# A change to a kernel

A Trainium2 kernel in raw Bass. Each change is traced through the code before it is run; then its result is given, and at the end why.

## The inputs

From the reference program:

~~~python
kernel_name = 'mk_xattn_ffn_d1_seqx_r8_c86f24'
~~~

The reference program's inputs, by name, type and shape:

~~~text
x: float32 [16, 128, 256]
ctx_1024: float32 [16, 128, 128]
fside_BxSx2_0: float32 [16, 128, 2]
L0_xattn_Wq: float32 [256, 256]
L0_xattn_Wkv: float32 [128, 512]
L0_xattn_Wout: float32 [256, 256]
L0_xattn_bout: float32 [256]
L0_ffn_gate_w: float32 [256, 8]
L0_ffn_gate_b: float32 [8]
L0_ffn_w1: float32 [8, 256, 1024]
L0_ffn_b1: float32 [8, 1024]
L0_ffn_w2: float32 [8, 1024, 256]
L0_ffn_b2: float32 [8, 256]
~~~

## The kernel

This version passes the check below. Parts that the changes do not touch are left out, as marked.

~~~python
from contextlib import ExitStack
import math
import numpy as np
import concourse.bass as bass
from concourse import mybir
F32 = mybir.dt.float32
F16 = mybir.dt.float16
I32 = mybir.dt.int32
ALU = mybir.AluOpType
ACT = mybir.ActivationFunctionType
AX = mybir.AxisListType
P = 128
B = 16
D = 256
DC = D // P
CD = 128
H = 32
HD = D // H
SLOT = 32
ROWT = P // SLOT
HG = H // ROWT
UNITS = 8
UH = H // UNITS
VW = SLOT
HALF = UNITS // 2
FIRST = 4
NPB = 2
E = 8
F = 1024
FC = F // P
EPS = 1e-5
QS = 64.0
XS = 64.0
WS = 256.0
MROW = 3 * HD
EXP_SCALE = 1.0 / (QS * QS * math.sqrt(HD))
TWO_PI = 2.0 * math.pi
TILES = 2 * B + E - 1
RSQRT_OPS = 15
CHAIN2 = 11
RSQRT_MAGIC = float(0x5F3759DF)
def count(b, per, k=None):
    return b * per + (per if k is None else k)
def rsqrt(eng, var, y, t, ti, done, base):
    n = [0]
    def chain(ins):
        n[0] += 1
        ins.then_inc(done, 1)
        eng.wait_ge(done, base + n[0])
    chain(eng.tensor_scalar(t[:, 0], var, EPS, None, ALU.add))
    chain(eng.tensor_copy(t[:, 1], t[:, 0].bitcast(I32)))
# ... lines 52 to 59 left out
def build(nc, x, ctx_in, pos, wq, wkv, wout, bout, gate_w, gate_b, w1, b1, w2, b2, out):
    with ExitStack() as ctx:
        def sb(name, shape, dt):
            return ctx.enter_context(nc.sbuf_tensor(name, shape, dt))
        x1 = sb("x1", [P, B * D], F32)
        logits = sb("logits", [P, B, E], F32)
        w1h = sb("w1h", [P, E * DC * F], F16)
        w1l = sb("w1l", [P, E * DC * F], F16)
        w2h = sb("w2h", [P, E * FC * D], F16)
        w2l = sb("w2l", [P, E * FC * D], F16)
        ident = sb("ident", [P, P], F32)
        ident16 = sb("ident16", [P, P], F16)
        x2_dram = nc.dram_tensor("x2_dram", (B * P, 2 * D), F16, kind="Internal").ap()
        y_dram = nc.dram_tensor("y_dram", (2 * B * P + TILES * P, D), F32, kind="Internal").ap()
        attention(nc, x, ctx_in, pos, wq, wkv, wout, bout, gate_w, gate_b, w1, w2,
                  x1, logits, w1h, w1l, w2h, w2l, ident, ident16, x2_dram)
        experts(nc, b1, b2, out, x1, logits, w1h, w1l, w2h, w2l, ident, ident16, x2_dram, y_dram)
def attention(nc, x, ctx_in, pos, wq, wkv, wout, bout, gate_w, gate_b, w1, w2,
              x1, logits, w1h, w1l, w2h, w2l, ident, ident16, x2_dram):
    w1_chunks = w1.rearrange("e (k p) f -> (e k) p f", p=P)
    w2_chunks = w2.rearrange("e (h c p) d -> (e h) p c d", p=P, h=2)
    with ExitStack() as ctx:
        def sb(name, shape, dt):
            return ctx.enter_context(nc.sbuf_tensor(name, shape, dt))
        def bank(name, shape, dt):
            return ctx.enter_context(nc.psum_tensor(name, shape, dt))
        def sem(name):
            return ctx.enter_context(nc.semaphore(name))
# ... lines 88 to 125 left out
        x2 = sb("x2", [P, 2, 2 * D], F16)
# ... lines 127 to 137 left out
        tk_16 = s_bank[0][:, :].bitcast(F16)
        tq2_16 = s_bank[1][:, :].bitcast(F16)
        names = """consts_ready setup_v setup_a setup_p x_loaded x_rest_loaded pos_loaded small_loaded
        w1_loaded w2_loaded tables_ready slots_ready stats1_ready
        pe_xT pe_qk pe_v pe_tk pe_tq1 pe_tq2 pe_s pe_st pe_av pe_oT pe_attnT pe_out pe_x2T pe_gate
        act_xT act_qk act_v act_tk act_x1 act_hi act_exp act_o act_attnT act_x2hi act_x2T act_w
        dve_ws dve_max dve_m dve_tq1 dve_tq2 dve_rec dve_norm dve_x1 dve_bn dve_stats dve_gate
        dve_xhat pool_xb pool_mul pool_rope pool_lo dve_chain dve_x2 pool_x2lo pool_w""".split()
        sems = {n: sem(n) for n in names}
        (consts_ready, setup_v, setup_a, setup_p, x_loaded, x_rest_loaded, pos_loaded, small_loaded,
         w1_loaded, w2_loaded, tables_ready, slots_ready, stats1_ready,
         pe_xT, pe_qk, pe_v, pe_tk, pe_tq1, pe_tq2, pe_s, pe_st, pe_av, pe_oT, pe_attnT, pe_out, pe_x2T, pe_gate,
         act_xT, act_qk, act_v, act_tk, act_x1, act_hi, act_exp, act_o, act_attnT, act_x2hi, act_x2T, act_w,
         dve_ws, dve_max, dve_m, dve_tq1, dve_tq2, dve_rec, dve_norm, dve_x1, dve_bn, dve_stats, dve_gate,
         dve_xhat, pool_xb, pool_mul, pool_rope, pool_lo, dve_chain, dve_x2, pool_x2lo, pool_w) = [sems[n] for n in names]
        ctx_loaded = [sem(f"ctx_loaded{i}") for i in range(2)]
        x2_stored = [sem(f"x2_stored{i}") for i in range(2)]
        def paired(b, par):
            return 8 * b + (16 if par == 0 else 8)
        def run_steps(eng, step):
            for s in range(-2, 4):
                step(s, s % 2)
            with eng.Fori(2, B // 2 - 2) as pair:
                step(2 * pair, 0)
                step(2 * pair + 1, 1)
            for s in range(B - 4, B + 3):
                step(s, s % 2)
        def has(b):
            return not isinstance(b, int) or 0 <= b < B
        def peeled(s):
            return isinstance(s, int)
        block = ctx.enter_context(nc.Block())
        @block.sync
        def _(sp):
            sp.dma_start(pos_sb[:], pos.rearrange("b p c -> p b c")).then_inc(pos_loaded, 16)
            x1_by_batch = x1[:, :].rearrange("p (b d) -> p b d", b=B)
            x_by_batch = x.rearrange("b p d -> p b d")
            sp.dma_start(x1_by_batch[:, 0:FIRST], x_by_batch[:, 0:FIRST]).then_inc(x_loaded, 16)
            for i in range(2):
                sp.dma_start(ctx_sb[:, i, :], ctx_in[i]).then_inc(ctx_loaded[i], 16)
            sp.dma_start(wq_sb[:], wq.rearrange("(c p) n -> p c n", p=P)).then_inc(small_loaded, 16)
            sp.dma_start(wkv_sb[:], wkv).then_inc(small_loaded, 16)
            sp.dma_start(x1_by_batch[:, FIRST:B], x_by_batch[:, FIRST:B]).then_inc(x_rest_loaded, 16)
            wout_heads = wout.rearrange("(a i j d) n -> a j i d n", a=2, i=UH, d=HD)
            for u in range(UNITS):
                sp.dma_start(wout_sb[(u % HALF) * SLOT:(u % HALF + 1) * SLOT, u // HALF, :],
                             wout_heads[u % 2, u // 2]).then_inc(small_loaded, 16)
            sp.dma_start(gw_sb[:], gate_w.rearrange("(c p) n -> p c n", p=P)).then_inc(small_loaded, 16)
            sp.dma_start(bout_bc[:], bout.rearrange("(a d) -> a d", a=1).to_broadcast([P, D])).then_inc(small_loaded, 16)
            sp.dma_start(gb_bc[:], gate_b.rearrange("(a d) -> a d", a=1).to_broadcast([P, E])).then_inc(small_loaded, 16)
            def step(s, par):
                c = s + 4
                if has(c):
                    sp.wait_ge(pe_xT, count(s + 2, 1))
                    sp.dma_start(ctx_sb[:, par, :], ctx_in[c] if peeled(s) else ctx_in[bass.ds(c, 1)].rearrange("a p c -> (a p) c")).then_inc(ctx_loaded[par], 16)
                if has(s + 1):
                    if has(s):
                        sp.wait_ge(act_w, count(s, 2))
                        sp.wait_ge(pool_w, count(s, 2))
                    c = s + 1
                    one = w1_chunks[c] if peeled(s) else w1_chunks[bass.ds(c, 1)].rearrange("a p f -> (a p) f")
                    two = w2_chunks[c] if peeled(s) else w2_chunks[bass.ds(c, 1)].rearrange("a p c d -> (a p) c d")
                    sp.dma_start(w1_stage[:], one).then_inc(w1_loaded, 16)
                    sp.dma_start(w2_stage[:].rearrange("p (c d) -> p c d", d=D), two).then_inc(w2_loaded, 16)
                b = s - 2
                if has(b):
                    sp.wait_ge(pool_x2lo, count(b, 1))
                    sp.dma_start(x2_dram[bass.ds(b * P, P), :], x2[:, par, :]).then_inc(x2_stored[par], 16)
            run_steps(sp, step)
            for i in range(2):
                sp.wait_ge(x2_stored[i], 16 * (B // 2))
        @block.gpsimd
        def _(pool):
            pool.memset(ident[:], 0.0).then_inc(setup_p, 1)
            pool.wait_ge(setup_p, 1)
            pool.affine_select(out=ident[:], in_=ident[:], compare_op=ALU.not_equal, fill=1.0, base=0,
                               pattern=[[-1, P]], channel_multiplier=1).then_inc(setup_p, 1)
            pool.wait_ge(setup_p, 2)
            pool.tensor_copy(ident16[:], ident[:]).then_inc(consts_ready, 1)
            pool.memset(qx[0][:], 0.0)
            pool.memset(qx[1][:], 0.0)
# ... lines 219 to 221 left out
            pool.wait_ge(setup_p, 3)
            pool.memset(kx[:, :, MROW], QS).then_inc(slots_ready, 1)
            def alone():
                pool.wait_ge(consts_ready, 1)
            def add_bias(b):
                pool.wait_ge(dve_xhat, count(b, 1))
                alone()
                xb = x1[:, bass.ds(b * D, D)]
                pool.tensor_tensor(xb, xb, bout_bc[:], ALU.add).then_inc(pool_xb, 1)
            def step(s, par):
                b = s + 1
                if has(b):
                    pool.wait_ge(act_hi, count(b, 1))
                    q4 = qx[1 - par][:].rearrange("p h (k d) -> p h k d", d=HD)
                    k4 = kx[:].rearrange("p h (k d) -> p h k d", d=HD)
                    pool.tensor_tensor(q4[:, :, 2, :], qk[:, 0, :].rearrange("p (h d) -> p h d", d=HD), q4[:, :, 0, :],
                                       ALU.subtract)
                    pool.tensor_tensor(k4[:, :, 1, :], qk[:, 1, :].rearrange("p (h d) -> p h d", d=HD), k4[:, :, 0, :],
                                       ALU.subtract).then_inc(pool_lo, 1)
                if has(s):
                    pool.wait_ge(act_w, count(s, 2, 1))
                    alone()
                    pool.tensor_tensor(w1l[:, bass.ds(s * F, F)], w1_stage[:], w1h[:, bass.ds(s * F, F)],
                                       ALU.subtract).then_inc(pool_w, 1)
                    pool.wait_ge(act_w, count(s, 2))
                    alone()
                    pool.tensor_tensor(w2l[:, bass.ds(s * F, F)], w2_stage[:], w2h[:, bass.ds(s * F, F)],
                                       ALU.subtract).then_inc(pool_w, 1)
                b = s + 2
                if has(b):
                    pool.wait_ge(act_qk, count(b, 1))
                    if peeled(b) and b == 0:
                        pool.wait_ge(tables_ready, 1)
                    for i, (dst, table) in enumerate(((qks, sin8), (qk, cos8))):
                        for j in range(2):
                            tab = table[:, bass.ds(b * HD, HD)].rearrange("p (a d) -> p a d", a=1).to_broadcast([P, H, HD])
                            pool.tensor_tensor(dst[:, j, :].rearrange("p (h d) -> p h d", d=HD),
                                               qk[:, j, :].rearrange("p (h d) -> p h d", d=HD), tab, ALU.mult).then_inc(pool_mul, 1)
                    pool.wait_ge(pool_mul, count(b, 4))
                    pairs_c = qk[:].rearrange("p i (n e) -> p (i n) e", e=2)
                    pairs_s = qks[:].rearrange("p i (n e) -> p (i n) e", e=2)
                    pool.tensor_tensor(pairs_c[:, :, 0], pairs_c[:, :, 0], pairs_s[:, :, 1], ALU.add)
                    pool.tensor_tensor(pairs_c[:, :, 1], pairs_c[:, :, 1], pairs_s[:, :, 0], ALU.add).then_inc(pool_rope, 1)
                b = s - 2
                if has(b):
                    pool.wait_ge(act_x2hi, count(b, 1))
                    pool.tensor_tensor(x2[:, par, D:2 * D], x2f[:], x2[:, par, 0:D],
                                       ALU.subtract).then_inc(pool_x2lo, 1)
                if has(s + 2):
                    add_bias(s + 2)
# ... lines 272 to 282 left out
            def split_weights(s, k):
                stage, hi, ready = ((w1_stage, w1h, 1), (w2_stage, w2h, 2))[k]
                act.wait_ge(dve_ws, count(s, 2, ready))
                act.copy(hi[:, bass.ds(s * F, F)], stage[:]).then_inc(act_w, 1)
# ... lines 287 to 369 left out
            def chain(ins):
                n[0] += 1
                ins.then_inc(setup_v, 1)
                dve.wait_ge(setup_v, n[0])
# ... lines 374 to 406 left out
            def normalize(b):
                dve.tensor_scalar(xhat[:], x1[:, bass.ds(b * D, D)], mv1[:, bass.ds(b * 2, 1)], rs1[:, bass.ds(b, 1)],
                                  ALU.subtract, ALU.mult).then_inc(dve_xhat, 1)
# ... lines 410 to 503 left out
            def pack_T(dst, src, done):
                for g in range(HG):
                    last = pe.transpose(dst[:, g * P:(g + 1) * P],
                                        src[:, g * ROWT:(g + 1) * ROWT, :].rearrange("p h d -> p (h d)"), ident16[:])
                last.then_inc(done, 1)
# ... lines 509 to 630 left out
                    pe.wait_ge(dve_m, count(s, 1))
                    pack_T(tq2_16, qx[par], pe_tq2)
            run_steps(pe, step)
def experts(nc, b1, b2, out, x1, logits, w1h, w1l, w2h, w2l, ident, ident16, x2_dram, y_dram):
    with ExitStack() as ctx:
        def sb(name, shape, dt):
            return ctx.enter_context(nc.sbuf_tensor(name, shape, dt))
        def bank(name, shape, dt):
            return ctx.enter_context(nc.psum_tensor(name, shape, dt))
        def sem(name):
            return ctx.enter_context(nc.semaphore(name))
        LAP = 6
        KT = 16
# ... lines 644 to 648 left out
        iota_f = sb("iota_f", [P, P], F32)
        mark_i = sb("mark_i", [P, B], I32)
        marks = sb("marks", [P, 2, B], F32)
        pad_i = sb("pad_i", [P, TILES], I32)
        tile_first_i = sb("tile_first_i", [P, TILES], I32)
        tile_first = sb("tile_first", [P, TILES], F32)
        pad_rows = sb("pad_rows", [P, TILES], F32)
        b1_rows = sb("b1_rows", [E * FC, P], F32)
        b1T = sb("b1T", [P, E * FC], F32)
        b2_bc = sb("b2_bc", [P, E * D], F32)
# ... lines 659 to 666 left out
        top1 = sb("top1", [P, B], F32)
        top2 = sb("top2", [P, B], F32)
        norm = sb("norm", [P, B], F32)
        weight = [sb(f"weight{i}", [P, B], F32) for i in range(2)]
        slot_f = sb("slot_f", [P, 2, B], F32)
        slot_i = sb("slot_i", [P, 2, B], I32)
        place_i = sb("place_i", [P, 2, B], I32)
# ... lines 674 to 676 left out
        place_hot = sb("place_hot", [P, 2, B, P], F16)
# ... lines 678 to 688 left out
        slot_mark = sb("slot_mark", [P, TILES], F32)
        slot_token = sb("slot_token", [P, TILES], F32)
        slot_row = sb("slot_row", [P, TILES], F32)
        slot_pad = sb("slot_pad", [P, TILES], F32)
        token_ids = sb("token_ids", [P, TILES], I32)
        row_ids = sb("row_ids", [P, TILES], I32)
        spare = sb("spare", [P, 1], F32)
        tile_tokens = [sb(f"tile_tokens{i}", [P, 1], I32) for i in range(2)]
        tile_rows = [sb(f"tile_rows{i}", [P, 1], I32) for i in range(2)]
        xg = [sb(f"xg{i}", [P, 2 * D], F16) for i in range(2)]
        xgT = [sb(f"xgT{i}", [P, 2 * DC, P], F16) for i in range(2)]
        h = [sb(f"h{i}", [P, FC * P], F32) for i in range(2)]
        hh = [sb(f"hh{i}", [P, FC * P], F16) for i in range(2)]
        hl = [sb(f"hl{i}", [P, FC * P], F16) for i in range(2)]
        y = [sb(f"y{i}", [P, D], F32) for i in range(2)]
        QB = B // 4
        yq = [place_hot[:].rearrange("p k b q -> p (k b q)").bitcast(F32).rearrange("p (k b d) -> p k b d", k=2, b=QB),
              sb("yq1", [P, 2, QB, D], F32)]
        h_bank = [bank(f"h_bank{i}", [P, 512], F32) for i in range(4)]
        x_bank = bank("x_bank", [P, 1024], F16)
        y_bank = [bank(f"y_bank{i}", [P, 512], F32) for i in range(2)]
        r_bank = bank("r_bank", [P, 512], F32)
        names = """consts ranks_in loaded shifted exp_ready routed ranks_ready tile_eq_ready b1_ready
        tile_hot_ready place_hot_ready marks_in ids_ready pe_b1 table_ready pool_hot pool_tokens pool_rows
        pe_x pe_h pe_y dve_x dve_hi dve_lo dve_y act_h combined stored""".split()
        sems = {n: sem("e_" + n) for n in names}
        (consts, ranks_in, loaded, shifted, exp_ready, routed, ranks_ready, tile_eq_ready, b1_ready,
         tile_hot_ready, place_hot_ready, marks_in, ids_ready, pe_b1, table_ready, pool_hot, pool_tokens, pool_rows,
         pe_x, pe_h, pe_y, dve_x, dve_hi, dve_lo, dve_y, act_h, combined, stored) = [sems[n] for n in names]
        x_gathered = [sem(f"x_gathered{i}") for i in range(2)]
        y_scattered = [sem(f"y_scattered{i}") for i in range(2)]
        y_loaded = [sem(f"y_loaded{i}") for i in range(2)]
        CONSTS = 13
        def shared(i, par):
            return 8 * i + (16 if par == 0 else 8)
        def within(i):
            return not isinstance(i, int) or 0 <= i < TILES
        def run_tiles(eng, step, engine=None, table=None, most=0):
            def numbers(i, n):
                if table is None:
                    return [None] * n
                _, values = nc.values_load_multi_w_load_instructions(
                    table[0:1, bass.ds(i, n)], engines=[engine], min_val=0, max_val=most,
                    skip_runtime_bounds_check_because="the tables hold a count of experts, from 0 and cut at E-1, times a size")
                return list(values)
            at = [None] * 3 + numbers(0, LAP + 1)
            for i in range(-3, LAP):
                step(i, i % 2, at[i + 3:i + 5])
            with eng.Fori(1, (TILES - 3) // LAP) as lap:
                at = numbers(LAP * lap, LAP + 1)
                for i in range(LAP):
                    step(LAP * lap + i, i % 2, at[i:i + 2])
            at = numbers(TILES - 3, 4)
            for i in range(3):
                step(TILES - 3 + i, (TILES - 3 + i) % 2, at[i:i + 2])
        def bc(ap, shape, at):
            s = {1: "p (a n) -> p a n", 2: "p (n a) -> p n a"}[at]
            return ap.rearrange(s, a=1).to_broadcast(shape)
        block = ctx.enter_context(nc.Block())
        @block.sync
        def _(sp):
            sp.dma_start(b1_rows[:], b1.rearrange("e (c p) -> (e c) p", p=P)).then_inc(loaded, 16)
            sp.dma_start(b2_bc[:], b2.rearrange("(a e) d -> a (e d)", a=1).to_broadcast([P, E * D])).then_inc(loaded, 16)
            for i in range(2):
                sp.wait_ge(y_scattered[i], 16 * ((TILES + 1 - i) // 2))
            rows = y_dram[0:2 * B * P, :].rearrange("(k b p) d -> k p b d", k=2, p=P)
            for q in range(B // QB):
                if q >= 2:
                    sp.wait_ge(combined, (q - 1) * QB)
                for k in range(2):
                    sp.dma_start(yq[q % 2][:, k], rows[k, :, q * QB:(q + 1) * QB]).then_inc(y_loaded[q % 2], 16)
        @block.gpsimd
        def _(pool):
            pool.memset(ones[:], 1.0).then_inc(consts, 1)
            pool.iota(iota_i[:], pattern=[[1, P]], base=0, channel_multiplier=0).then_inc(consts, 1)
            pool.iota(mark_i[:], pattern=[[P, B]], base=1, channel_multiplier=1).then_inc(consts, 1)
            pool.iota(pad_i[:], pattern=[[P, TILES]], base=2 * B * P, channel_multiplier=1).then_inc(consts, 1)
            pool.iota(tile_first_i[:], pattern=[[P, TILES]], base=0, channel_multiplier=0).then_inc(consts, 1)
            pool.memset(lower[:], 1.0).then_inc(consts, 1)
            pool.wait_ge(consts, 6)
            pool.affine_select(out=below[:], in_=ones[:], compare_op=ALU.is_gt, fill=0.0, base=0,
                               pattern=[[1, P]], channel_multiplier=-1).then_inc(consts, 1)
            pool.affine_select(out=lower[:], in_=lower[:], compare_op=ALU.is_gt, fill=0.0, base=0,
                               pattern=[[1, E], [-1, E]], channel_multiplier=0).then_inc(consts, 1)
            pool.tensor_copy(iota_f[:], iota_i[:]).then_inc(consts, 1)
            pool.tensor_copy(iota_16[:], iota_i[:]).then_inc(consts, 1)
            pool.tensor_copy(pad_rows[:], pad_i[:]).then_inc(consts, 1)
            pool.tensor_copy(tile_first[:], tile_first_i[:]).then_inc(consts, 1)
            pool.tensor_copy(marks[:, 0, :], mark_i[:]).then_inc(consts, 1)
            pool.wait_ge(consts, CONSTS)
            pool.tensor_scalar(marks[:, 1, :], marks[:, 0, :], -1.0, None, ALU.mult).then_inc(pool_hot, 1)
            pool.wait_ge(pool_hot, 1)
            for k in range(2):
                pool.wait_ge(tile_eq_ready, k + 1)
                pool.tensor_tensor(tile_hot[:, k], tile_hot[:, k], bc(marks[:, k, :], [P, B, TILES], 2), ALU.mult).then_inc(tile_hot_ready, 1)
            def column(dst, ids, i, done):
                pool.wait_ge(consts, CONSTS)
                pool.tensor_copy(dst[:], ids[:, bass.ds(i, 1)]).then_inc(done, 1)
                pool.wait_ge(done, i + 1)
                if not isinstance(i, int):
                    pool.tensor_tensor(spare[:], ones[:, 0:1], ones[:, 0:1], ALU.mult)
            pool.wait_ge(ids_ready, 1)
            def step(i, par, _):
                if within(i + 3):
                    t = i + 3
                    tp = 1 - par
                    if not isinstance(i, int) or t >= 2:
                        pool.wait_ge(pe_x, t - 1)
                    column(tile_tokens[tp], token_ids, t, pool_tokens)
                    pool.indirect_dma_start(out=xg[tp][:], out_offset=None, in_=x2_dram,
                                            in_offset=bass.IndirectOffsetOnAxis(ap=tile_tokens[tp][:], axis=0)).then_inc(x_gathered[tp], 16)
                if within(i):
                    if not isinstance(i, int) or i >= 2:
                        pool.wait_ge(y_scattered[par], shared(i - 2, par))
                    pool.wait_ge(dve_y, i + 1)
                    column(tile_rows[par], row_ids, i, pool_rows)
                    pool.indirect_dma_start(out=y_dram, out_offset=bass.IndirectOffsetOnAxis(ap=tile_rows[par][:], axis=0),
                                            in_=y[par][:], in_offset=None).then_inc(y_scattered[par], 16)
            run_tiles(pool, step)
        @block.scalar
        def _(act):
            act.wait_ge(shifted, 1)
            act.activation(prob[:], prob[:], ACT.Exp).then_inc(exp_ready, 1)
            act.wait_ge(table_ready, 3)
            act.wait_ge(b1_ready, 1)
            def step(i, par, at):
                if not within(i + 1):
                    return
                t = i + 1
                for k in range(2):
                    act.wait_ge(pe_h, count(t, 2, k + 1))
                    if not isinstance(t, int) or t >= 2:
                        act.wait_ge(dve_lo, count(t - 2, 2, k + 1))
                    for c in range(4):
                        f = 4 * k + c
                        last = act.activation(h[1 - par][:, f * P:(f + 1) * P], h_bank[2 * (1 - par) + k][:, c * P:(c + 1) * P],
                                              ACT.Gelu_apprx_tanh, bias=b1T[:, bass.ds(at[1] + f, 1)], scale=1.0 / (XS * WS))
                    last.then_inc(act_h, 1)
            run_tiles(act, step, mybir.EngineType.Activation, b1_at, (E - 1) * FC)
            for b in range(B):
                act.wait_ge(combined, b + 1)
                act.dma_start(out[b], x1[:, b * D:(b + 1) * D]).then_inc(stored, 16)
            act.wait_ge(stored, 16 * B)
        @block.vector
        def _(dve):
            n = [0]
            def chain(ins):
                n[0] += 1
                ins.then_inc(routed, 1)
                dve.wait_ge(routed, n[0])
            full = [P, B, E]
            chain(dve.tensor_reduce(top[:], logits[:], AX.X, ALU.max))
            dve.tensor_tensor(prob[:], logits[:], bc(top[:], full, 2), ALU.subtract).then_inc(shifted, 1)
            dve.wait_ge(exp_ready, 1)
            chain(dve.tensor_reduce(norm[:], prob[:], AX.X, ALU.add))
            chain(dve.reciprocal(norm[:], norm[:]))
            chain(dve.tensor_tensor(prob[:], prob[:], bc(norm[:], full, 2), ALU.mult))
            dve.wait_ge(consts, CONSTS)
            experts_iota = iota_f[:, 0:E].rearrange("p (a e) -> p a e", a=1).to_broadcast(full)
            def best(p, value, mask):
# ... lines 849 to 856 left out
            dve.tensor_tensor(chosen[:], first[:], second[:], ALU.add).then_inc(ranks_in, 1)
            chain(dve.tensor_tensor(norm[:], top1[:], top2[:], ALU.add))
            chain(dve.reciprocal(norm[:], norm[:]))
            dve.tensor_tensor(weight[0][:], top1[:], norm[:], ALU.mult)
            chain(dve.tensor_tensor(weight[1][:], top2[:], norm[:], ALU.mult))
            dve.wait_ge(ranks_ready, 1)
            ranks = r_bank[:, 0:P].rearrange("p (b e) -> p b e", e=E)
            thresholds = iota_f[:, 0:KT].rearrange("p (a k) -> p a k", a=1).to_broadcast([P, E, KT])
# ... lines 865 to 882 left out
            for k in range(2):
                dve.tensor_tensor(tile_hot[:, k], columns, bc(tile_start[:, k, :], by_tile, 2), ALU.is_equal).then_inc(tile_eq_ready, 1)
            for k in range(2):
                for b in range(B):
                    dve.tensor_scalar(place_hot[:, k, b, :], iota_16[:], place[:, k, b:b + 1], None,
                                      ALU.is_equal).then_inc(place_hot_ready, 1)
            dve.wait_ge(pe_b1, 1)
            dve.tensor_copy(b1T[:], h_bank[0][:, 0:E * FC]).then_inc(b1_ready, 1)
            dve.wait_ge(marks_in, 1)
            chain(dve.tensor_copy(slot_mark[:], y_bank[1][:, 0:TILES]))
            dve.tensor_scalar(slot_row[:], slot_mark[:], 0.0, float(B * P), ALU.is_lt, ALU.mult)
            dve.scalar_tensor_tensor(slot_pad[:], slot_mark[:], 0.0, pad_rows[:], ALU.is_equal, ALU.mult)
            chain(dve.scalar_tensor_tensor(slot_token[:], slot_mark[:], -1.0, slot_mark[:], ALU.mult, ALU.max))
            chain(dve.tensor_scalar(slot_token[:], slot_token[:], 1.0, -1.0, ALU.max, ALU.add))
            dve.tensor_copy(token_ids[:], slot_token[:])
            chain(dve.tensor_tensor(slot_row[:], slot_row[:], slot_token[:], ALU.add))
            chain(dve.tensor_tensor(slot_row[:], slot_row[:], slot_pad[:], ALU.add))
            dve.tensor_copy(row_ids[:], slot_row[:]).then_inc(ids_ready, 1)
            chain(dve.tensor_tensor(ends[:], starts[:], tiles[:], ALU.add))
            chain(dve.tensor_tensor(past[:], ends[0:1, :].rearrange("p (a e) -> p a e", a=1).to_broadcast([1, TILES + 1, E]),
                                    iota_f[0:1, 0:TILES + 1].rearrange("p (t a) -> p t a", a=1).to_broadcast([1, TILES + 1, E]), ALU.is_le))
            chain(dve.tensor_reduce(tile_f[:], past[:], AX.X, ALU.add))
            for at, size in ((w_at, DC * F), (b1_at, FC), (b2_at, D)):
                dve.tensor_scalar(at[:], tile_f[:], float(E - 1), float(size), ALU.min, ALU.mult).then_inc(table_ready, 1)
            dve.wait_ge(loaded, 32)
            dve.wait_ge(table_ready, 3)
            def step(i, par, at):
                def split(t, tp, k):
                    half = slice(k * 512, (k + 1) * 512)
                    dve.wait_ge(act_h, count(t, 2, k + 1))
                    if k == 0 and (not isinstance(t, int) or t >= 2):
                        dve.wait_ge(pe_y, t - 1)
                    dve.tensor_scalar(hh[tp][:, half], h[tp][:, half], XS, None, ALU.mult).then_inc(dve_hi, 1)
                    dve.wait_ge(dve_hi, count(t, 2, k + 1))
                    dve.scalar_tensor_tensor(hl[tp][:, half], h[tp][:, half], XS, hh[tp][:, half],
                                             ALU.mult, ALU.subtract).then_inc(dve_lo, 1)
                if within(i):
                    split(i, par, 1)
                if within(i + 2):
                    t = i + 2
                    dve.wait_ge(pe_x, t + 1)
                    if not isinstance(t, int) or t >= 2:
                        dve.wait_ge(pe_h, count(t - 2, 2))
                    dve.tensor_copy(xgT[par][:], x_bank[:, 0:2 * D].rearrange("p (c t) -> p c t", t=P)).then_inc(dve_x, 1)
                if within(i + 1):
                    split(i + 1, 1 - par, 0)
                if within(i):
                    dve.wait_ge(pe_y, i + 1)
                    if not isinstance(i, int) or i >= 2:
                        dve.wait_ge(y_scattered[par], shared(i - 2, par))
                    dve.scalar_tensor_tensor(y[par][:], y_bank[par][:, 0:D], 1.0 / (XS * WS), b2_bc[:, bass.ds(at[0], D)],
                                             ALU.mult, ALU.add).then_inc(dve_y, 1)
            run_tiles(dve, step, mybir.EngineType.DVE, b2_at, (E - 1) * D)
            for b in range(B):
                q, j = divmod(b, QB)
                xb = x1[:, b * D:(b + 1) * D]
                if j == 0:
                    dve.wait_ge(y_loaded[q % 2], 32 * (q // 2 + 1))
                chain(dve.scalar_tensor_tensor(xb, yq[q % 2][:, 0, j], weight[0][:, b:b + 1], xb, ALU.mult, ALU.add))
                dve.scalar_tensor_tensor(xb, yq[q % 2][:, 1, j], weight[1][:, b:b + 1], xb, ALU.mult, ALU.add).then_inc(combined, 1)
        @block.tensor
        def _(pe):
            pe.wait_ge(loaded, 32)
            pe.transpose(h_bank[0][:, 0:E * FC], b1_rows[:], ident[0:E * FC, 0:E * FC]).then_inc(pe_b1, 1)
            pe.wait_ge(consts, CONSTS)
            pe.wait_ge(ranks_in, 1)
            flat = chosen[:].rearrange("p b e -> p (b e)")
            pe.matmul(r_bank[:, 0:P], below[:], flat, start=True, stop=False)
            for b in range(B - 1):
                after = bc(chosen[:, b, :], [P, B - 1 - b, E], 1)
                pe.matmul(r_bank[:, (b + 1) * E:P].rearrange("p (b e) -> p b e", e=E), ones[:], after, start=False, stop=(b == B - 2))
            for b in range(B):
                last = pe.matmul(r_bank[:, P:P + E], ones[:], chosen[:, b, :], start=(b == 0), stop=(b == B - 1))
            last.then_inc(ranks_ready, 1)
            for k in range(2):
                pe.wait_ge(tile_hot_ready, k + 1)
                for b in range(B):
                    pe.wait_ge(place_hot_ready, k * B + b + 1)
                    last = pe.matmul(y_bank[1][:, 0:TILES], place_hot[:, k, b, :], tile_hot[:, k, b, :],
                                     start=(k == 0 and b == 0), stop=(k == 1 and b == B - 1))
            last.then_inc(marks_in, 1)
            pe.wait_ge(ids_ready, 1)
            pe.wait_ge(b1_ready, 1)
            pe.wait_ge(table_ready, 3)
            def step(i, par, at):
                t, tp = i + 1, 1 - par
                if within(t):
                    pe.wait_ge(dve_x, t + 1)
                for f in range(FC):
                    k, c = divmod(f, 4)
                    if within(t):
                        if c == 0 and (not isinstance(t, int) or t >= 2):
                            pe.wait_ge(act_h, count(t - 2, 2, k + 1))
                        terms = [(w, x, d) for d in range(DC) for w, x in ((w1h, 0), (w1h, DC), (w1l, 0))]
                        for m, (w, x, d) in enumerate(terms):
                            last = pe.matmul(h_bank[2 * tp + k][:, c * P:(c + 1) * P],
                                             w[:, bass.ds(at[1] + (d * F + f * P), P)], xgT[tp][:, x + d, :],
                                             start=(m == 0), stop=(m == len(terms) - 1))
                        if c == 3:
                            last.then_inc(pe_h, 1)
                    if f == 3 and within(i + 2):
                        pe.wait_ge(x_gathered[par], shared(i + 2, par))
                        if not isinstance(i, int) or i + 2 >= 1:
                            pe.wait_ge(dve_x, i + 2)
                        for n in range(2 * DC):
                            last = pe.transpose(x_bank[:, n * P:(n + 1) * P], xg[par][:, n * P:(n + 1) * P], ident16[:])
                        last.then_inc(pe_x, 1)
                    if within(i):
                        if f == 0 and (not isinstance(i, int) or i >= 2):
                            pe.wait_ge(dve_y, i - 1)
                        if c == 0:
                            pe.wait_ge(dve_lo, count(i, 2, k + 1))
                        for m, (a, w) in enumerate(((hh, w2h), (hl, w2h), (hh, w2l))):
                            last = pe.matmul(y_bank[par][:, 0:D], a[par][:, f * P:(f + 1) * P],
                                             w[:, bass.ds(at[0] + f * D, D)],
                                             start=(f == 0 and m == 0), stop=(f == FC - 1 and m == 2))
                if within(i):
                    last.then_inc(pe_y, 1)
            run_tiles(pe, step, mybir.EngineType.PE, w_at, (E - 1) * DC * F)
_INS = ['x', 'ctx_1024', 'fside_BxSx2_0', 'L0_xattn_Wq', 'L0_xattn_Wkv', 'L0_xattn_Wout', 'L0_xattn_bout',
        'L0_ffn_gate_w', 'L0_ffn_gate_b', 'L0_ffn_w1', 'L0_ffn_b1', 'L0_ffn_w2', 'L0_ffn_b2']
_OUTS = [((16, 128, 256), 'float32')]
def kernel(**inputs):
# ... lines 1006 to 1011 left out
    for name in _INS:
        a = _np.ascontiguousarray(inputs[name])
        arrays[f"in_{name}_dram"] = a
        args.append(nc.dram_tensor(f"in_{name}_dram", a.shape, _mybir.dt.from_np(a.dtype), kind="ExternalInput").ap())
    for i, (shape, dtype) in enumerate(_OUTS):
        dt = _mybir.dt.from_np(_np.dtype(dtype))
        args.append(nc.dram_tensor(f"out_{i}_dram", shape, dt, kind="ExternalOutput").ap())
# ... lines 1019 to 1023 left out
~~~

## The check

Each version is built for the chip and then run in the instruction-level simulator with its race detector on. The run must end, and the outputs must be finite and agree with the reference within bounds. A version can fail by a data race, a semaphore race, a deadlock, NaN or inf, wrong values, a read of memory that it has not written, or a refusal by the build. The simulator fills memory that was never written with NaN and refuses most reads of bytes that still belong to an earlier tile.

## Change 1, to the kernel above

~~~diff
--- before.py
+++ after.py
@@ -35,6 +35,7 @@
 MROW = 3 * HD
 EXP_SCALE = 1.0 / (QS * QS * math.sqrt(HD))
 TWO_PI = 2.0 * math.pi
+ROW = D + 2
 TILES = 2 * B + E - 1
 RSQRT_OPS = 15
 CHAIN2 = 11
@@ -69,13 +70,13 @@
         w2l = sb("w2l", [P, E * FC * D], F16)
         ident = sb("ident", [P, P], F32)
         ident16 = sb("ident16", [P, P], F16)
-        x2_dram = nc.dram_tensor("x2_dram", (B * P, 2 * D), F16, kind="Internal").ap()
-        y_dram = nc.dram_tensor("y_dram", (2 * B * P + TILES * P, D), F32, kind="Internal").ap()
+        x2_dram = nc.dram_tensor("x2_dram", (B * P, ROW), I32, kind="Internal").ap()
+        sum_dram = nc.dram_tensor("sum_dram", (B * P + P, D), F32, kind="Internal").ap()
         attention(nc, x, ctx_in, pos, wq, wkv, wout, bout, gate_w, gate_b, w1, w2,
-                  x1, logits, w1h, w1l, w2h, w2l, ident, ident16, x2_dram)
-        experts(nc, b1, b2, out, x1, logits, w1h, w1l, w2h, w2l, ident, ident16, x2_dram, y_dram)
+                  x1, logits, w1h, w1l, w2h, w2l, ident, ident16, x2_dram, sum_dram)
+        experts(nc, b1, b2, out, x1, logits, w1h, w1l, w2h, w2l, ident, ident16, x2_dram, sum_dram)
 def attention(nc, x, ctx_in, pos, wq, wkv, wout, bout, gate_w, gate_b, w1, w2,
-              x1, logits, w1h, w1l, w2h, w2l, ident, ident16, x2_dram):
+              x1, logits, w1h, w1l, w2h, w2l, ident, ident16, x2_dram, sum_dram):
     w1_chunks = w1.rearrange("e (k p) f -> (e k) p f", p=P)
     w2_chunks = w2.rearrange("e (h c p) d -> (e h) p c d", p=P, h=2)
     with ExitStack() as ctx:
@@ -138,14 +139,14 @@
         tk_16 = s_bank[0][:, :].bitcast(F16)
         tq2_16 = s_bank[1][:, :].bitcast(F16)
         names = """consts_ready setup_v setup_a setup_p x_loaded x_rest_loaded pos_loaded small_loaded
-        w1_loaded w2_loaded tables_ready slots_ready stats1_ready
+        w1_loaded w2_loaded tables_ready slots_ready stats1_ready sum_stored
         pe_xT pe_qk pe_v pe_tk pe_tq1 pe_tq2 pe_s pe_st pe_av pe_oT pe_attnT pe_out pe_x2T pe_gate
         act_xT act_qk act_v act_tk act_x1 act_hi act_exp act_o act_attnT act_x2hi act_x2T act_w
         dve_ws dve_max dve_m dve_tq1 dve_tq2 dve_rec dve_norm dve_x1 dve_bn dve_stats dve_gate
         dve_xhat pool_xb pool_mul pool_rope pool_lo dve_chain dve_x2 pool_x2lo pool_w""".split()
         sems = {n: sem(n) for n in names}
         (consts_ready, setup_v, setup_a, setup_p, x_loaded, x_rest_loaded, pos_loaded, small_loaded,
-         w1_loaded, w2_loaded, tables_ready, slots_ready, stats1_ready,
+         w1_loaded, w2_loaded, tables_ready, slots_ready, stats1_ready, sum_stored,
          pe_xT, pe_qk, pe_v, pe_tk, pe_tq1, pe_tq2, pe_s, pe_st, pe_av, pe_oT, pe_attnT, pe_out, pe_x2T, pe_gate,
          act_xT, act_qk, act_v, act_tk, act_x1, act_hi, act_exp, act_o, act_attnT, act_x2hi, act_x2T, act_w,
          dve_ws, dve_max, dve_m, dve_tq1, dve_tq2, dve_rec, dve_norm, dve_x1, dve_bn, dve_stats, dve_gate,
@@ -202,10 +203,14 @@
                 b = s - 2
                 if has(b):
                     sp.wait_ge(pool_x2lo, count(b, 1))
-                    sp.dma_start(x2_dram[bass.ds(b * P, P), :], x2[:, par, :]).then_inc(x2_stored[par], 16)
+                    sp.dma_start(x2_dram[bass.ds(b * P, P), 0:D], x2[:, par, :].bitcast(I32)).then_inc(x2_stored[par], 16)
+                    sp.wait_ge(act_x1, count(b, 1))
+                    sp.dma_start(sum_dram[bass.ds(b * P, P), :], x1[:, bass.ds(b * D, D)]).then_inc(sum_stored, 16)
             run_steps(sp, step)
+            sp.dma_start(sum_dram[B * P:(B + 1) * P, :], x1[:, 0:D]).then_inc(sum_stored, 16)
             for i in range(2):
                 sp.wait_ge(x2_stored[i], 16 * (B // 2))
+            sp.wait_ge(sum_stored, 16 * (B + 1))
         @block.gpsimd
         def _(pool):
             pool.memset(ident[:], 0.0).then_inc(setup_p, 1)
@@ -631,7 +636,7 @@
                     pe.wait_ge(dve_m, count(s, 1))
                     pack_T(tq2_16, qx[par], pe_tq2)
             run_steps(pe, step)
-def experts(nc, b1, b2, out, x1, logits, w1h, w1l, w2h, w2l, ident, ident16, x2_dram, y_dram):
+def experts(nc, b1, b2, out, x1, logits, w1h, w1l, w2h, w2l, ident, ident16, x2_dram, sum_dram):
     with ExitStack() as ctx:
         def sb(name, shape, dt):
             return ctx.enter_context(nc.sbuf_tensor(name, shape, dt))
@@ -649,10 +654,10 @@
         iota_f = sb("iota_f", [P, P], F32)
         mark_i = sb("mark_i", [P, B], I32)
         marks = sb("marks", [P, 2, B], F32)
-        pad_i = sb("pad_i", [P, TILES], I32)
+        pad_i = sb("pad_i", [P, 1], I32)
         tile_first_i = sb("tile_first_i", [P, TILES], I32)
         tile_first = sb("tile_first", [P, TILES], F32)
-        pad_rows = sb("pad_rows", [P, TILES], F32)
+        pad_row = sb("pad_row", [P, 1], F32)
         b1_rows = sb("b1_rows", [E * FC, P], F32)
         b1T = sb("b1T", [P, E * FC], F32)
         b2_bc = sb("b2_bc", [P, E * D], F32)
@@ -667,7 +672,7 @@
         top1 = sb("top1", [P, B], F32)
         top2 = sb("top2", [P, B], F32)
         norm = sb("norm", [P, B], F32)
-        weight = [sb(f"weight{i}", [P, B], F32) for i in range(2)]
+        weights = sb("weights", [P, B, 2], F32)
         slot_f = sb("slot_f", [P, 2, B], F32)
         slot_i = sb("slot_i", [P, 2, B], I32)
         place_i = sb("place_i", [P, 2, B], I32)
@@ -690,34 +695,32 @@
         slot_token = sb("slot_token", [P, TILES], F32)
         slot_row = sb("slot_row", [P, TILES], F32)
         slot_pad = sb("slot_pad", [P, TILES], F32)
+        is_choice = [sb(f"is_choice{i}", [P, TILES], F32) for i in range(2)]
+        slot_weight = sb("slot_weight", [P, TILES], F32)
         token_ids = sb("token_ids", [P, TILES], I32)
         row_ids = sb("row_ids", [P, TILES], I32)
         spare = sb("spare", [P, 1], F32)
         tile_tokens = [sb(f"tile_tokens{i}", [P, 1], I32) for i in range(2)]
         tile_rows = [sb(f"tile_rows{i}", [P, 1], I32) for i in range(2)]
-        xg = [sb(f"xg{i}", [P, 2 * D], F16) for i in range(2)]
+        xg = [sb(f"xg{i}", [P, ROW], I32) for i in range(2)]
         xgT = [sb(f"xgT{i}", [P, 2 * DC, P], F16) for i in range(2)]
         h = [sb(f"h{i}", [P, FC * P], F32) for i in range(2)]
         hh = [sb(f"hh{i}", [P, FC * P], F16) for i in range(2)]
         hl = [sb(f"hl{i}", [P, FC * P], F16) for i in range(2)]
         y = [sb(f"y{i}", [P, D], F32) for i in range(2)]
-        QB = B // 4
-        yq = [place_hot[:].rearrange("p k b q -> p (k b q)").bitcast(F32).rearrange("p (k b d) -> p k b d", k=2, b=QB),
-              sb("yq1", [P, 2, QB, D], F32)]
         h_bank = [bank(f"h_bank{i}", [P, 512], F32) for i in range(4)]
         x_bank = bank("x_bank", [P, 1024], F16)
         y_bank = [bank(f"y_bank{i}", [P, 512], F32) for i in range(2)]
         r_bank = bank("r_bank", [P, 512], F32)
         names = """consts ranks_in loaded shifted exp_ready routed ranks_ready tile_eq_ready b1_ready
         tile_hot_ready place_hot_ready marks_in ids_ready pe_b1 table_ready pool_hot pool_tokens pool_rows
-        pe_x pe_h pe_y dve_x dve_hi dve_lo dve_y act_h combined stored""".split()
+        pe_x pe_h pe_y dve_x dve_weight dve_hi dve_lo dve_yb dve_y act_h weights_ready weights_stored stored""".split()
         sems = {n: sem("e_" + n) for n in names}
         (consts, ranks_in, loaded, shifted, exp_ready, routed, ranks_ready, tile_eq_ready, b1_ready,
          tile_hot_ready, place_hot_ready, marks_in, ids_ready, pe_b1, table_ready, pool_hot, pool_tokens, pool_rows,
-         pe_x, pe_h, pe_y, dve_x, dve_hi, dve_lo, dve_y, act_h, combined, stored) = [sems[n] for n in names]
+         pe_x, pe_h, pe_y, dve_x, dve_weight, dve_hi, dve_lo, dve_yb, dve_y, act_h, weights_ready, weights_stored, stored) = [sems[n] for n in names]
         x_gathered = [sem(f"x_gathered{i}") for i in range(2)]
         y_scattered = [sem(f"y_scattered{i}") for i in range(2)]
-        y_loaded = [sem(f"y_loaded{i}") for i in range(2)]
         CONSTS = 13
         def shared(i, par):
             return 8 * i + (16 if par == 0 else 8)
@@ -744,25 +747,27 @@
         def bc(ap, shape, at):
             s = {1: "p (a n) -> p a n", 2: "p (n a) -> p n a"}[at]
             return ap.rearrange(s, a=1).to_broadcast(shape)
+        PARTS = 4
+        out_rows = out.rearrange("b p d -> (b p) d")
         block = ctx.enter_context(nc.Block())
         @block.sync
         def _(sp):
             sp.dma_start(b1_rows[:], b1.rearrange("e (c p) -> (e c) p", p=P)).then_inc(loaded, 16)
             sp.dma_start(b2_bc[:], b2.rearrange("(a e) d -> a (e d)", a=1).to_broadcast([P, E * D])).then_inc(loaded, 16)
+            sp.wait_ge(weights_ready, 1)
+            sp.dma_start(x2_dram[:, D:ROW].rearrange("(b p) c -> p b c", p=P), weights[:].bitcast(I32)).then_inc(weights_stored, 16)
             for i in range(2):
                 sp.wait_ge(y_scattered[i], 16 * ((TILES + 1 - i) // 2))
-            rows = y_dram[0:2 * B * P, :].rearrange("(k b p) d -> k p b d", k=2, p=P)
-            for q in range(B // QB):
-                if q >= 2:
-                    sp.wait_ge(combined, (q - 1) * QB)
-                for k in range(2):
-                    sp.dma_start(yq[q % 2][:, k], rows[k, :, q * QB:(q + 1) * QB]).then_inc(y_loaded[q % 2], 16)
+            rows = B * P // PARTS
+            for i in range(PARTS):
+                sp.dma_start(out_rows[i * rows:(i + 1) * rows, :], sum_dram[i * rows:(i + 1) * rows, :]).then_inc(stored, 16)
+            sp.wait_ge(stored, 16 * PARTS)
         @block.gpsimd
         def _(pool):
             pool.memset(ones[:], 1.0).then_inc(consts, 1)
             pool.iota(iota_i[:], pattern=[[1, P]], base=0, channel_multiplier=0).then_inc(consts, 1)
             pool.iota(mark_i[:], pattern=[[P, B]], base=1, channel_multiplier=1).then_inc(consts, 1)
-            pool.iota(pad_i[:], pattern=[[P, TILES]], base=2 * B * P, channel_multiplier=1).then_inc(consts, 1)
+            pool.iota(pad_i[:], pattern=[[0, 1]], base=B * P, channel_multiplier=1).then_inc(consts, 1)
             pool.iota(tile_first_i[:], pattern=[[P, TILES]], base=0, channel_multiplier=0).then_inc(consts, 1)
             pool.memset(lower[:], 1.0).then_inc(consts, 1)
             pool.wait_ge(consts, 6)
@@ -772,7 +777,7 @@
                                pattern=[[1, E], [-1, E]], channel_multiplier=0).then_inc(consts, 1)
             pool.tensor_copy(iota_f[:], iota_i[:]).then_inc(consts, 1)
             pool.tensor_copy(iota_16[:], iota_i[:]).then_inc(consts, 1)
-            pool.tensor_copy(pad_rows[:], pad_i[:]).then_inc(consts, 1)
+            pool.tensor_copy(pad_row[:], pad_i[:]).then_inc(consts, 1)
             pool.tensor_copy(tile_first[:], tile_first_i[:]).then_inc(consts, 1)
             pool.tensor_copy(marks[:, 0, :], mark_i[:]).then_inc(consts, 1)
             pool.wait_ge(consts, CONSTS)
@@ -788,22 +793,25 @@
                 if not isinstance(i, int):
                     pool.tensor_tensor(spare[:], ones[:, 0:1], ones[:, 0:1], ALU.mult)
             pool.wait_ge(ids_ready, 1)
+            pool.wait_ge(weights_stored, 16)
             def step(i, par, _):
                 if within(i + 3):
                     t = i + 3
                     tp = 1 - par
                     if not isinstance(i, int) or t >= 2:
-                        pool.wait_ge(pe_x, t - 1)
+                        pool.wait_ge(dve_weight, count(t - 2, 2))
                     column(tile_tokens[tp], token_ids, t, pool_tokens)
                     pool.indirect_dma_start(out=xg[tp][:], out_offset=None, in_=x2_dram,
                                             in_offset=bass.IndirectOffsetOnAxis(ap=tile_tokens[tp][:], axis=0)).then_inc(x_gathered[tp], 16)
                 if within(i):
                     if not isinstance(i, int) or i >= 2:
                         pool.wait_ge(y_scattered[par], shared(i - 2, par))
+                    if not isinstance(i, int) or i >= 1:
+                        pool.wait_ge(y_scattered[1 - par], shared(i - 1, 1 - par))
                     pool.wait_ge(dve_y, i + 1)
                     column(tile_rows[par], row_ids, i, pool_rows)
-                    pool.indirect_dma_start(out=y_dram, out_offset=bass.IndirectOffsetOnAxis(ap=tile_rows[par][:], axis=0),
-                                            in_=y[par][:], in_offset=None).then_inc(y_scattered[par], 16)
+                    pool.indirect_dma_start(out=sum_dram, out_offset=bass.IndirectOffsetOnAxis(ap=tile_rows[par][:], axis=0),
+                                            in_=y[par][:], in_offset=None, compute_op=ALU.add).then_inc(y_scattered[par], 16)
             run_tiles(pool, step)
         @block.scalar
         def _(act):
@@ -825,10 +833,6 @@
                                               ACT.Gelu_apprx_tanh, bias=b1T[:, bass.ds(at[1] + f, 1)], scale=1.0 / (XS * WS))
                     last.then_inc(act_h, 1)
             run_tiles(act, step, mybir.EngineType.Activation, b1_at, (E - 1) * FC)
-            for b in range(B):
-                act.wait_ge(combined, b + 1)
-                act.dma_start(out[b], x1[:, b * D:(b + 1) * D]).then_inc(stored, 16)
-            act.wait_ge(stored, 16 * B)
         @block.vector
         def _(dve):
             n = [0]
@@ -857,8 +861,8 @@
             dve.tensor_tensor(chosen[:], first[:], second[:], ALU.add).then_inc(ranks_in, 1)
             chain(dve.tensor_tensor(norm[:], top1[:], top2[:], ALU.add))
             chain(dve.reciprocal(norm[:], norm[:]))
-            dve.tensor_tensor(weight[0][:], top1[:], norm[:], ALU.mult)
-            chain(dve.tensor_tensor(weight[1][:], top2[:], norm[:], ALU.mult))
+            dve.tensor_tensor(weights[:, :, 0], top1[:], norm[:], ALU.mult)
+            dve.tensor_tensor(weights[:, :, 1], top2[:], norm[:], ALU.mult).then_inc(weights_ready, 1)
             dve.wait_ge(ranks_ready, 1)
             ranks = r_bank[:, 0:P].rearrange("p (b e) -> p b e", e=E)
             thresholds = iota_f[:, 0:KT].rearrange("p (a k) -> p a k", a=1).to_broadcast([P, E, KT])
@@ -890,14 +894,14 @@
             dve.tensor_copy(b1T[:], h_bank[0][:, 0:E * FC]).then_inc(b1_ready, 1)
             dve.wait_ge(marks_in, 1)
             chain(dve.tensor_copy(slot_mark[:], y_bank[1][:, 0:TILES]))
-            dve.tensor_scalar(slot_row[:], slot_mark[:], 0.0, float(B * P), ALU.is_lt, ALU.mult)
-            dve.scalar_tensor_tensor(slot_pad[:], slot_mark[:], 0.0, pad_rows[:], ALU.is_equal, ALU.mult)
+            dve.scalar_tensor_tensor(slot_pad[:], slot_mark[:], 0.0, pad_row[:].to_broadcast([P, TILES]), ALU.is_equal, ALU.mult)
             chain(dve.scalar_tensor_tensor(slot_token[:], slot_mark[:], -1.0, slot_mark[:], ALU.mult, ALU.max))
             chain(dve.tensor_scalar(slot_token[:], slot_token[:], 1.0, -1.0, ALU.max, ALU.add))
-            dve.tensor_copy(token_ids[:], slot_token[:])
-            chain(dve.tensor_tensor(slot_row[:], slot_row[:], slot_token[:], ALU.add))
-            chain(dve.tensor_tensor(slot_row[:], slot_row[:], slot_pad[:], ALU.add))
-            dve.tensor_copy(row_ids[:], slot_row[:]).then_inc(ids_ready, 1)
+            dve.tensor_copy(token_ids[:], slot_token[:]).then_inc(ids_ready, 1)
+            chain(dve.tensor_tensor(slot_row[:], slot_token[:], slot_pad[:], ALU.add))
+            dve.tensor_copy(row_ids[:], slot_row[:])
+            dve.tensor_scalar(is_choice[0][:], slot_mark[:], 0.0, None, ALU.is_gt)
+            chain(dve.tensor_scalar(is_choice[1][:], slot_mark[:], 0.0, None, ALU.is_lt))
             chain(dve.tensor_tensor(ends[:], starts[:], tiles[:], ALU.add))
             chain(dve.tensor_tensor(past[:], ends[0:1, :].rearrange("p (a e) -> p a e", a=1).to_broadcast([1, TILES + 1, E]),
                                     iota_f[0:1, 0:TILES + 1].rearrange("p (t a) -> p t a", a=1).to_broadcast([1, TILES + 1, E]), ALU.is_le))
@@ -924,6 +928,11 @@
                     if not isinstance(t, int) or t >= 2:
                         dve.wait_ge(pe_h, count(t - 2, 2))
                     dve.tensor_copy(xgT[par][:], x_bank[:, 0:2 * D].rearrange("p (c t) -> p c t", t=P)).then_inc(dve_x, 1)
+                    pair = xg[par][:, D:ROW].bitcast(F32)
+                    this = slot_weight[:, bass.ds(t, 1)]
+                    dve.tensor_scalar(this, pair[:, 0:1], is_choice[0][:, bass.ds(t, 1)], None, ALU.mult).then_inc(dve_weight, 1)
+                    dve.wait_ge(dve_weight, count(t, 2, 1))
+                    dve.scalar_tensor_tensor(this, pair[:, 1:2], is_choice[1][:, bass.ds(t, 1)], this, ALU.mult, ALU.add).then_inc(dve_weight, 1)
                 if within(i + 1):
                     split(i + 1, 1 - par, 0)
                 if within(i):
@@ -931,15 +940,10 @@
                     if not isinstance(i, int) or i >= 2:
                         dve.wait_ge(y_scattered[par], shared(i - 2, par))
                     dve.scalar_tensor_tensor(y[par][:], y_bank[par][:, 0:D], 1.0 / (XS * WS), b2_bc[:, bass.ds(at[0], D)],
-                                             ALU.mult, ALU.add).then_inc(dve_y, 1)
+                                             ALU.mult, ALU.add).then_inc(dve_yb, 1)
+                    dve.wait_ge(dve_yb, i + 1)
+                    dve.tensor_scalar(y[par][:], y[par][:], slot_weight[:, bass.ds(i, 1)], None, ALU.mult).then_inc(dve_y, 1)
             run_tiles(dve, step, mybir.EngineType.DVE, b2_at, (E - 1) * D)
-            for b in range(B):
-                q, j = divmod(b, QB)
-                xb = x1[:, b * D:(b + 1) * D]
-                if j == 0:
-                    dve.wait_ge(y_loaded[q % 2], 32 * (q // 2 + 1))
-                chain(dve.scalar_tensor_tensor(xb, yq[q % 2][:, 0, j], weight[0][:, b:b + 1], xb, ALU.mult, ALU.add))
-                dve.scalar_tensor_tensor(xb, yq[q % 2][:, 1, j], weight[1][:, b:b + 1], xb, ALU.mult, ALU.add).then_inc(combined, 1)
         @block.tensor
         def _(pe):
             pe.wait_ge(loaded, 32)
@@ -985,7 +989,7 @@
                         if not isinstance(i, int) or i + 2 >= 1:
                             pe.wait_ge(dve_x, i + 2)
                         for n in range(2 * DC):
-                            last = pe.transpose(x_bank[:, n * P:(n + 1) * P], xg[par][:, n * P:(n + 1) * P], ident16[:])
+                            last = pe.transpose(x_bank[:, n * P:(n + 1) * P], xg[par][:, n * (P // 2):(n + 1) * (P // 2)].bitcast(F16), ident16[:])
                         last.then_inc(pe_x, 1)
                     if within(i):
                         if f == 0 and (not isinstance(i, int) or i >= 2):
~~~

### Trace

**Step 1. The diff in order.**
- `ROW = D + 2` = 258. `x2_dram` becomes I32 [2048, 258]. `y_dram` gives way to `sum_dram`, F32 [2176, 256].
- Attention SP: x2 is stored as I32 in columns 0:256. x1 goes to `sum_dram` per batch and once more for the pad rows. New semaphore `sum_stored`.
- Experts buffers: `pad_i`/`pad_row` [P,1], `weights` [P,B,2], `is_choice`, `slot_weight`, `xg` I32 [P,258]. `yq` and `weight` go.
- Semaphores: `dve_weight`, `dve_yb`, `weights_ready`, `weights_stored` arrive. `combined` and `y_loaded` go.
- SP: weights go into columns 256:258, and at the end four DRAM copies move `sum_dram` to `out`.
- Pool: gather waits on `dve_weight`; scatter accumulates and waits on the previous scatter.
- ACT loses the output loop. DVE has new row ids, choice masks, slot weights and a y scale, and loses the combine. PE transposes a bitcast view.

**Step 2. Initialising `sum_dram`.** Is x1 final when SP reads batch b? SP has already met `pool_x2lo` ≥ b+1, which follows `act_x2hi`. The lines producing `x2f`, the last x1 write and the increment of `act_x1` are left out; the name and `count(b, 1)` indicate one increment per batch, and nothing printed contradicts it. The visible x1 writer in the steps, `add_bias`, touches only slice b, well before x2 of b. Trips: s=2 gives b=0 and rows 0..127; s=9 gives b=7; s=17 gives b=15; s=18 gives b=16, excluded by `has`. In the loop, b=2*pair-2 and the source is `x1[:, bass.ds(b * D, D)]`, an SBUF address from a register. The Trainium skill gives the SBUF base as entry 0 of the DGE table, so such an address has a base to be formed from. The pad copy reads batch 0 after b=0 is finished. In total 16+1 DMAs, and SP waits for 16*17 = 272: every one must land before the block ends.

**Step 3. x2 and weight columns.** x2 is [P,512] F16, bitcast to [P,256] I32, matching `0:D`. Weights: `(b p) c -> p b c` has shape [128,16,2], matching `weights`. A mark is 1+p+128b and a token is mark-1, so row b*128+p carries its own weights. Are both columns written before the store? `weights[:, :, 0]` has no increment, but the next DVE instruction has `.then_inc(weights_ready, 1)`; the Trainium skill describes the VectorE queue as strict FIFO, with a held successor starting only after earlier work, and both ops start at partition 0 in SBUF. The increment comes from the later instruction. Removing `chain` lowers `n` along with the increments, so later `routed` waits stay aligned. `norm` is covered by the chained reciprocal. Gather waits `weights_stored` 16, which comes from that one DMA.

**Step 4. Row ids.** `ids_ready` now fires at `token_ids`, ahead of `row_ids`. Can Pool read `row_ids` early? Its first read is in step 0, after `pool.wait_ge(dve_y, i + 1)`. DVE reaches that increment only after `chain(... is_choice[1] ...)` and several later chained waits, all behind the `row_ids` copy. So it is written. Values: mark 0 gives token 0 and row 2048+p; mark ±m gives row m-1. Maximum 2175 fits 2176 rows. `pad_row[:].to_broadcast([P, TILES])` stretches the size-1 dimension to 39. `slot_pad` is followed by two chained ops before `slot_row` reads it. Constants: six increments, then seven, still 13.

**Step 5. Gather and slot weights.** A gather of t writes `xg[t%2]`, whose tile t-2 has two readers, PE and DVE. Pool waits `count(t-2, 2)` = 2t-2. DVE's two increments for t-2 come after its `pe_x` ≥ t-1 wait, so both readers and the old `tile_tokens` use are covered. For t=2 the value is 2; for t=20, 38; for t=38, 74. DVE step i uses t=i+2 and `xg[par]`, same parity as PE's `x_gathered[par]`. Its `pe_x` wait carries the gather's completion through PE. The first weight op takes column 256 times `is_choice[0]`, the wait is 2t+1, and the second adds column 257 times `is_choice[1]`. All are F32 [P,1] operands in SBUF. Marks are positive for k=0 and negative for k=1, so top1 and top2 pair correctly; pads get weight zero.

**Step 6. Scaling y.** The first op increments `dve_yb`; the wait is i+1; then y is scaled in place and `dve_y` rises. `slot_weight` of tile i was written two steps back on the same engine, ahead of the op behind that wait. Pool scatters only after `dve_y` ≥ i+1. PE's reuse of `y_bank` waits on the still later `dve_y`.

**Step 7. Accumulating scatter.** The Trainium skill warns that nothing holds the destination bytes between an accumulate's read and write, and that a repeated index in one DMA loses an addend. Within a tile: one expert, each token at most once provided the two choices differ (`best` is left out), and pads use 2048+p per partition. Across tiles: scatter i waits `y_scattered[1 - par]` ≥ shared(i-1). For i=1 that is 16, for i=2 par 1: 16, for i=3 par 0: 32, for i=38: 8*37+8 = 304, which is 19 odd scatters. Each is the full count, so consecutive accumulates never overlap. Accumulate is issued from GpSimd, as required. The final SP waits are 320 and 304 for 20 and 19 scatters.

**Step 8. Could the new waits form a circle?** Pool step i needs DVE's weights of tile i+1, in DVE step i-1 before its y part. That step needs `pe_x` of i+1 from PE step i-1, whose gather Pool issued in step i-2. DVE step i-2's y part needs scatter i-4, already issued. The added scatter wait looks only to i-1. Pool's start at t=0,1 skips the wait, and t=2 needs DVE step -2, which needs gather 0. No circle appears.

**Step 9. Remainder.** Transpose slices of 64 I32 words bitcast to 128 F16, n=0..3 ending at word 256, ahead of the weights. The four output copies cover 512 rows each, 2048 in all, with wait 64. Removing ACT's loop, DVE's combine and SP's `yq` loads removes both sides of `combined` and `y_loaded`. The freed `yq1` of 8 KiB per partition exceeds the additions.

**Step 10. Weighing.** No printed line leaves a conflict. The result is x1 plus both weighted outputs. The riskiest access is the accumulate into `sum_dram`, closed by `pool.wait_ge(y_scattered[1 - par], shared(i - 1, 1 - par))`. What remains uncertain is the unseen `act_x1`. The forecast is that the version passes.

Verdict before the run: it passes the check (chance of passing: 83 in 100).

### Result

The version passed the check.

## Why change 1 passed

A near version produced NaN or inf:

~~~text
NonfiniteError: weights has 148 nan elements, 1.806640625%
~~~

From that version to this one (the hunks that bear on the fault; 4 others are left out):

~~~diff
--- before.py
+++ after.py
@@ -71,5 +71,5 @@
         ident = sb("ident", [P, P], F32)
         ident16 = sb("ident16", [P, P], F16)
-        x2_dram = nc.dram_tensor("x2_dram", (B * P, ROW), F16, kind="Internal").ap()
+        x2_dram = nc.dram_tensor("x2_dram", (B * P, ROW), I32, kind="Internal").ap()
         sum_dram = nc.dram_tensor("sum_dram", (B * P + P, D), F32, kind="Internal").ap()
         attention(nc, x, ctx_in, pos, wq, wkv, wout, bout, gate_w, gate_b, w1, w2,
@@ -703,5 +703,5 @@
         tile_tokens = [sb(f"tile_tokens{i}", [P, 1], I32) for i in range(2)]
         tile_rows = [sb(f"tile_rows{i}", [P, 1], I32) for i in range(2)]
-        xg = [sb(f"xg{i}", [P, ROW], F16) for i in range(2)]
+        xg = [sb(f"xg{i}", [P, ROW], I32) for i in range(2)]
         xgT = [sb(f"xgT{i}", [P, 2 * DC, P], F16) for i in range(2)]
         h = [sb(f"h{i}", [P, FC * P], F32) for i in range(2)]
@@ -756,6 +756,5 @@
             sp.dma_start(b2_bc[:], b2.rearrange("(a e) d -> a (e d)", a=1).to_broadcast([P, E * D])).then_inc(loaded, 16)
             sp.wait_ge(weights_ready, 1)
-            sp.dma_start(x2_dram[:, 2 * D:ROW].rearrange("(b p) c -> p b c", p=P),
-                         weights[:].rearrange("p b k -> p (b k)").bitcast(F16).rearrange("p (b c) -> p b c", b=B)).then_inc(weights_stored, 16)
+            sp.dma_start(x2_dram[:, D:ROW].rearrange("(b p) c -> p b c", p=P), weights[:].bitcast(I32)).then_inc(weights_stored, 16)
             for i in range(2):
                 sp.wait_ge(y_scattered[i], 16 * ((TILES + 1 - i) // 2))
~~~

The delicate place is carrying two F32 weights through a table that otherwise holds F16 pairs. The table and its gathered copy are I32, and the store reads `weights[:].bitcast(I32)`. An integer view has no NaN pattern, so the finiteness check has nothing to refuse, and the bytes travel unchanged until `xg[par][:, D:ROW].bitcast(F32)` restores them.

The near version stored the same bytes through a `bitcast(F16)` view. `weights` has 128 × 16 × 2 = 4096 F32 values, which are 8192 F16 halves, and 148/8192 is exactly the reported 1.806640625%. So the message counts halves, not weights. A weight is between 0 and 1, so its upper half reads as a finite F16; the NaNs therefore sit in low mantissa halves whose five F16 exponent bits are all ones, which random bits give about once in 32, near 128 of 4096. Likely the store is the access reported, since the message names only `weights`.

The deciding rule, that a finiteness check reads bytes in the dtype of the view through which the operand is read, comes from the message. A same-dtype DMA copy is plain memcpy by the DMA page, so the F16 view would likely do no harm on a chip; not run.

The other risk, overlapping accumulates, is closed by `pool.wait_ge(y_scattered[1 - par], shared(i - 1, 1 - par))`.

The trace in hindsight. The forecast was right. Step 7 settled the largest hazard: its values 16, 16, 32 and 304 recount correctly, as do 320 and 304 at the end. Of the I32 views, step 3 checked only that the shapes match and never asked why they are integer, which is the point the near run exposes.

Step 3 also leans on "a held successor starting only after earlier work, and both ops start at partition 0". By the Vector engine page an instruction is held when start quadrants differ, so equal starts give no hold; that ground does not support the claim.

Step 2 rested on the unprinted producer of `act_x1`, step 7 on the unprinted `best`. The pass settles both for the simulator only.

To carry over. When raw F32 bytes are carried through a buffer of another dtype, check which dtype each copy declares: an F16 view can turn mantissa halves into NaN for this finiteness check, while an I32 view cannot.
